# A change to a kernel

A Trainium2 kernel in raw Bass. Each change is traced through the code before it is run; then its result is given, and at the end why.

## The inputs

From the reference program:

~~~python
kernel_name = 'mk_vit_tower_postln_d1_tok_img768_r4_eac02f'
~~~

The reference program's inputs, by name, type and shape:

~~~text
x: float32 [16, 96, 96, 3]
L0_tok_W: float32 [768, 192]
L0_tok_b: float32 [192]
L0_attn_w_qkv: float32 [2304, 192]
L0_attn_w_out: float32 [192, 768]
L0_attn_b_out: float32 [192]
L0_attn_scale: float32 [12]
L0_ffn_Wr: float32 [192, 8]
L0_ffn_br: float32 [8]
L0_ffn_Wgu: float32 [8, 192, 384]
L0_ffn_bgu: float32 [8, 384]
L0_ffn_Wd: float32 [8, 192, 192]
L0_ffn_bd: float32 [8, 192]
~~~

## The kernel

This version passes the check below. Parts that the changes do not touch are left out, as marked.

~~~python
import math
import concourse.bass as bass
from concourse import mybir
from contextlib import ExitStack
D = 192
DA, DB = 128, 64
PD, NC = 768, 6
B, SEQ = 16, 36
T = B * SEQ
TH = T // 2
H, DH = 12, 64
NP = H // 2
E, FI = 8, 192
NPAIR = E // 2
NT = 3 * NPAIR
IMG = 3
GRP = IMG * SEQ
SIZES = [GRP] * (B // IMG) + [SEQ * (B % IMG)] * (B % IMG > 0)
OFFS = [GRP * g for g in range(len(SIZES))]
NG = len(SIZES)
NU = 2 * NG
TSIZES = [GRP, GRP, GRP, 124, 128]
TOFFS = [0, GRP, 2 * GRP, 3 * GRP, 3 * GRP + 124]
NTT = len(TSIZES)
LATE = 3
BANK = 512
HB = 3
NE = HB + 1
LN_EPS, NORM_EPS = 1e-5, 1e-8
ALPHA, LIMIT = 1.702, 7.0
GLU_LIMIT = LIMIT / (1.0 + math.exp(-ALPHA * LIMIT))
MASKED = -2.0 ** 126
C_TOKB, C_BOUT, C_SCALE, C_BR, C_BGU, C_IOTA, C_WR, C_BD = 0, 2, 4, 10, 18, 42, 50, 66
C_SMALL = C_BD + D
TD = 96
LAST_LO = 2 * NT - 2
NACT = 6
XW = T + 2 * 128
STG = 6
ACT_RAW = (6, 7)
STGW = 768
def vit_layer(nc, xw_in, w_qkv_a, w_qkv_b, w_out, w_gu_a, w_gu_b, w_down, small, out):
    f32, f32r, bf16, u32 = mybir.dt.float32, mybir.dt.float32r, mybir.dt.bfloat16, mybir.dt.uint32
    ALU = mybir.AluOpType
    ACT = mybir.ActivationFunctionType
    X = mybir.AxisListType.X
    ctx = ExitStack()
    with ctx:
        def sb(name, shape, dt=f32):
            return ctx.enter_context(nc.sbuf_tensor(name, shape, dt))
        def sem(name):
            return ctx.enter_context(nc.semaphore(name))
        def f(ap):
            return ap.bitcast(f32)
# ... lines 55 to 65 left out
        V = reg_x[:, 0:NG * PD].rearrange("p (g n) -> p g n", g=NG)
        reg_q = sb("reg_q", [128, 2 * NP * T])
        qk = reg_q[:, :].rearrange("p (m n) -> p m n", m=2 * NP)
        glu = reg_q[:, 0:1152].rearrange("p (s n) -> p s n", s=4)
        upw = reg_q[:, 1152:2304].rearrange("p (s n) -> p s n", s=4)
# ... lines 71 to 78 left out
        PT = reg_p[:, 12 * GRP:24 * GRP].rearrange("p (k n) -> p k n", k=2)
# ... lines 80 to 108 left out
        mask_r = sb("mask_r", [128, HB * GRP], bf16)
        inv_scale = sb("inv_scale", [128, NP])
        bup1 = sb("bup1", [128, NT])
        tbo = sb("tbo", [128, 2])
        small_eps = sb("small_eps", [128, 1])
        warm = sb("warm", [128, 1])
        half = sb("half", [128, 1])
        euler = sb("euler", [128, 1])
        mx_r = sb("mx_r", [128, 2, 6], f32r)
        psum_e = sb("psum_e", [128, 2, 6])
        rinv = sb("rinv", [128, 2, 6])
        stats = sb("stats", [128, 6])
        mv = sb("mv", [128, 2])
        var_e = sb("var_e", [128, 1])
        rstd = sb("rstd", [128, 1])
        lg = sb("lg", [128, 8])
        top = sb("top", [128, 8])
        top_i = sb("top_i", [128, 8], u32)
        rt = sb("rt", [128, 8])
        far = sb("far", [128, 2, 8])
        p2 = sb("p2", [128, 2])
        w2 = sb("w2", [128, 3, 128])
        ps = ctx.enter_context(nc.psum_tensor("ps", [128, 8, BANK], f32))
        def halves(bank):
            return ps[:, bank:bank + 2, 0:TH]
        def two(ap):
            return ap.rearrange("p (a n) -> p a n", a=2)
        def probabilities(u):
            return (Pr[:, 0], Pr[:, 1], Pr2)[u % 3]
        def o_tiles(g):
            if g < LATE:
                return oT[:, g % 2, :, 0:SIZES[g]]
            o = OFFS[g] - OFFS[LATE]
            return qk[:, NP:2 * NP, o:o + SIZES[g]]
        def o_stationary(i, m):
            if i < LATE:
                return oT[:, i % 2, m, 0:TSIZES[i]]
            o = TOFFS[i] - TOFFS[LATE]
            return qk[:, NP + m, o:o + TSIZES[i]]
        W_BATCH = [(0, 1, 2), (3, 4)]
        s_x = [sem(f"s_x{i}") for i in range(NC)]
        s_piece = [sem(f"s_piece{i}") for i in range(17)]
        (s_small, s_wo, s_out, s_rows, s_onehot, s_rawa) = [
            sem(n) for n in ("s_small", "s_wo", "s_out", "s_rows", "s_onehot", "s_rawa")]
        (s_filler, s_fill, s_sel, s_const, s_smprep, s_smhi, s_xhi, s_xlo, s_whi, s_wlod, s_wlop, s_tok, s_hthi, s_htlo, s_hb,
         s_qk, s_sq, s_raw, s_ssq, s_ssk, s_fold, s_root, s_eps0, s_rec0, s_r0, s_nln, s_r, s_v, s_vev, s_qn, s_kn0, s_kn,
         s_s, s_mx, s_sub, s_e, s_sum, s_rinv, s_p, s_pt, s_ptev, s_pv, s_oev, s_op,
         s_st, s_mv, s_ve, s_rstd, s_h1, s_ht, s_h1hi, s_h1lo, s_lgm, s_lg, s_top, s_gap, s_ti, s_idx, s_egap,
         s_rs, s_p1, s_far, s_p2, s_w2, s_wt, s_w2hi, s_w2lo,
         s_gm, s_um, s_bm, s_glu, s_u, s_b, s_act, s_ahi, s_alo, s_alod, s_dn, s_z, s_zd, s_zt, s_zs,
         s_zst, s_zmv, s_zve, s_zrstd, s_znb, s_zr1, s_znb1, s_res) = [
            sem(n) for n in (
                "s_filler s_fill s_sel s_const s_smprep s_smhi s_xhi s_xlo s_whi s_wlod s_wlop s_tok s_hthi s_htlo s_hb "
                "s_qk s_sq s_raw s_ssq s_ssk s_fold s_root s_eps0 s_rec0 s_r0 s_nln s_r s_v s_vev s_qn s_kn0 s_kn "
                "s_s s_mx s_sub s_e s_sum s_rinv s_p s_pt s_ptev s_pv s_oev s_op "
                "s_st s_mv s_ve s_rstd s_h1 s_ht s_h1hi s_h1lo s_lgm s_lg s_top s_gap s_ti s_idx s_egap "
                "s_rs s_p1 s_far s_p2 s_w2 s_wt s_w2hi s_w2lo "
                "s_gm s_um s_bm s_glu s_u s_b s_act s_ahi s_alo s_alod s_dn s_z s_zd s_zt s_zs "
                "s_zst s_zmv s_zve s_zrstd s_znb s_zr1 s_znb1 s_res").split()]
        pieces = []
        for s in range(3):
            pieces.append([(w_qkv_a[s], 0, 128)])
            pieces.append([(w_qkv_b[s], 0, 64), (w_qkv_b[s], 64, 128)])
        P_GU = [(6, 7), (8, 9), (11, 12), (14, 15)]
        P_WD = [10, 13, 16]
        for i in range(NPAIR):
            pieces.append([(w_gu_a[i], 0, 128)])
            pieces.append([(w_gu_b[i], 0, 64), (w_gu_b[i], 64, 128)])
            if i >= 1:
                pieces.append([(w_down[i - 1], 0, 128)])
        def raw_piece(k):
            return stage[:, k % STG, :]
        def arrival(k):
            return s_piece[k], 16 * len(pieces[k])
        def gu_place(s):
            return (s + 3) % NPAIR
        def piece_dst(k):
            if k < 6:
                return wqkv[:, k // 2, k % 2]
            s = [i for i in range(NPAIR) if k in P_GU[i]][0]
            return wgu[:, gu_place(s), P_GU[s].index(k)]
        def lo_done(k):
            return (s_wlod, k + 1) if k < 2 else (s_wlop, w_count(k))
        def w_count(k):
            return k - 1 + sum(1 for i in P_WD if i <= k)
        uses = [("qk", m) for m in range(10)] + [("sum", 0), ("qk", 10), ("qk", 11), ("v", 0), ("v", 1), ("sum", 1)]
        uses += [("v", g) for g in range(2, NG)]
        slot = {use: 2 * (n % 4) for n, use in enumerate(uses)}
        def slot_read(use):
            n = uses.index(use)
            if n < 4:
                return None
            kind, j = uses[n - 4]
            if kind == "qk" and j in ACT_RAW:
                return s_rawa, j - ACT_RAW[0] + 1
            if kind == "qk" and j > ACT_RAW[-1]:
                return s_raw, j + 1 - len(ACT_RAW)
            return {"qk": s_raw, "sum": s_root, "v": s_vev}[kind], j + 1
        def s_bank(u):
            return 2 * (u % 2)
        O_BANK = 6
        L_BANK, HT_COL, LG_COL = 7, 0, 480
        ACC = 4
        B_BANK = O_BANK
        def lg_col(g):
            return LG_COL + 8 * (g == NTT - 1)
        def ht_bank(g):
            return O_BANK if g < 2 else L_BANK
        def wt_bank(b):
            return (O_BANK, L_BANK)[b]
        def place(n):
            return n if n < Z0_AT else n + 1
        Z0_AT = NT + 4
        def e_bank(n):
            return 2 * (place(n) % 2)
        Z_BANK0 = 2 * (Z0_AT % 2)
        Z_BANKS1 = (2, 3, L_BANK)
        def z_place(a, i):
            return (Z_BANK0 + i // 2, D * (i % 2)) if a == 0 else (Z_BANKS1[i], 0)
        block = ctx.enter_context(nc.Block())
        @block.sync
        def _(sp):
            for c in range(NC):
                sp.dma_start(xs[:, c], xw_in[c]).then_inc(s_x[c], 16)
            sp.dma_start(sm[:, :], small).then_inc(s_small, 16)
            for k in range(len(pieces)):
                if k >= STG:
                    sp.wait_ge(*lo_done(k - STG))
                for src, p0, p1 in pieces[k]:
                    sp.dma_start(raw_piece(k)[p0:p1, :], src).then_inc(s_piece[k], 16)
                if k == 5:
                    sp.dma_start(wout[:, :, :], w_out).then_inc(s_wo, 16)
            for j in range(6):
                sp.wait_ge(s_res, j + 1)
                sp.dma_start(out[TD * j:TD * j + TD, :], res[0:TD, j, :]).then_inc(s_out, 16)
            sp.wait_ge(s_out, 16 * 6)
        @block.gpsimd
        def _(pool):
            nc.gpsimd.memset(filler, 0.0).then_inc(s_filler, 1)
            for t, value in ((ident[:, :], 0.0), (fold[:, :], 0.0), (mask_lf, 0.0),
                             (half[:, :], -0.5), (euler[:, :], math.e), (w2[:, :, :], 0.0), (mask_rf, MASKED)):
                nc.gpsimd.memset(t, value).then_inc(s_fill, 1)
            pool.wait_ge(s_fill, 7)
            def fill(ap, base, pattern, value, n):
                pool.wait_ge(s_sel, n)
                nc.gpsimd.affine_select(out=ap, in_=ap, compare_op=ALU.not_equal, fill=value, base=base,
                                        pattern=pattern, channel_multiplier=1).then_inc(s_sel, 1)
            nc.gpsimd.affine_select(out=ident[:, :], in_=ident[:, :], compare_op=ALU.not_equal, fill=1.0, base=0,
                                    pattern=[[-1, 128]], channel_multiplier=1).then_inc(s_sel, 1)
            fold3 = fold[:, :].rearrange("p (a n) -> p a n", a=2)
            fill(fold3, 0, [[0, 2], [-1, 64]], 1.0, 1)
            fill(fold3, -64, [[0, 2], [-1, 64]], 1.0, 2)
            for i in range(2):
                fill(mask_lf.rearrange("p (a n) -> p a n", a=IMG), -64 * i, [[-1, IMG], [0, SEQ]], 1.0, 3 + 2 * i)
                fill(mask_rf.rearrange("p (h a n) -> p h a n", h=HB, a=IMG), -64 * i, [[0, HB], [-1, IMG], [0, SEQ]],
                     0.0, 4 + 2 * i)
            def w_lo(k):
                pool.wait_ge(*arrival(k))
                pool.wait_ge(s_whi, k + 1)
                raw = raw_piece(k)
                if k in P_WD:
                    c = 4 * P_WD.index(k)
                    raw = raw.rearrange("p (c n) -> p c n", c=4)
                    nc.gpsimd.tensor_tensor(wd[:, c:c + 4, 256:384], raw[:, :, 0:DA], f(wd[:, c:c + 4, 0:DA]),
                                            ALU.subtract).then_inc(s_wlop, 1)
                    nc.gpsimd.tensor_tensor(wd[:, c:c + 4, 192:256], raw[:, :, DA:D], f(wd[:, c:c + 4, 128:192]),
                                            ALU.subtract).then_inc(s_wlop, 1)
                else:
                    dst = piece_dst(k)
                    if k >= 8:
                        pool.wait_ge(s_v, NG)
                    nc.gpsimd.tensor_tensor(dst[:, 1, :], raw, f(dst[:, 0, :]), ALU.subtract).then_inc(s_wlop, 1)
            def add_square(m):
                pool.wait_ge(s_sq, m + 1)
                if m > 7:
                    pool.wait_ge(s_ssk, m - 7)
                nc.gpsimd.tensor_tensor(ss[:, 1], ss[:, 1], sq[:, m % 3], ALU.add).then_inc(s_ssk, 1)
# ... lines 286 to 289 left out
            def k_norm(g):
                n, o = SIZES[g], OFFS[g]
                kk = qk[:, NP:2 * NP, o:o + n]
                if g == 1:
                    pool.wait_ge(s_r, 2)
                    pool.wait_ge(s_raw, 12 - len(ACT_RAW))
                    pool.wait_ge(s_rawa, len(ACT_RAW))
                nc.gpsimd.tensor_tensor(kk, kk, rnorm[:, 1:2, o:o + n].to_broadcast([128, NP, n]),
                                        ALU.mult).then_inc(s_kn, 1)
            def probs(u):
                n = SIZES[u // 2]
                pool.wait_ge(s_rinv, u + 1)
                pp = probabilities(u)[0:n, 0:6 * n].rearrange("p (h j) -> p h j", h=6)
                nc.gpsimd.tensor_tensor(pp, pp, rinv[0:n, u % 2, :].unsqueeze(2).to_broadcast([n, 6, n]),
                                        ALU.mult).then_inc(s_p, 1)
            def root(g, n, ve, done):
                pool.wait_ge(ve, g + 1)
                nc.gpsimd.tensor_tensor(rstd[0:n, :], var_e[0:n, :], half[0:n, :], ALU.pow).then_inc(done, 1)
            def gap_exp(g):
                n = TSIZES[g]
                pool.wait_ge(s_gap, g + 1)
                nc.gpsimd.tensor_tensor(rt[0:n, 3:4], euler[0:n, :], rt[0:n, 2:3], ALU.pow).then_inc(s_egap, 1)
            def z_root_tile(i):
                pool.wait_ge(s_zve, 2 + i)
                nc.gpsimd.tensor_tensor(zrstd[0:TD, 1, i:i + 1], zvar[0:TD, 1, i:i + 1], half[0:TD, :], ALU.pow)\
                    .then_inc(s_zr1, 1)
            def z_root():
                pool.wait_ge(s_zve, 1)
                nc.gpsimd.tensor_tensor(zrstd[0:TD, 0, :], zvar[0:TD, 0, :], half[0:TD, :].to_broadcast([TD, 3]),
                                        ALU.pow).then_inc(s_zrstd, 1)
            def act_lo(n):
                pool.wait_ge(s_ahi, n + 1)
                nc.gpsimd.tensor_tensor(acts[:, n % NACT, 1], act_f[:, n % 4], f(acts[:, n % NACT, 0]),
                                        ALU.subtract).then_inc(s_alo, 1)
# ... lines 324 to 356 left out
            for n in range(7, LAST_LO):
                act_lo(n)
                if n == NT + 8:
                    z_root()
            for i in range(3):
                z_root_tile(i)
        @block.scalar
        def _(act):
            def x_hi(c):
                act.wait_ge(s_x[c], 16)
                nc.scalar.activation(xw[:, c, 0, :], xs[:, c, :], ACT.Copy).then_inc(s_xhi, 1)
            def w_hi(k):
                act.wait_ge(*arrival(k))
                raw = raw_piece(k)
                if k in P_WD:
                    c = 4 * P_WD.index(k)
                    dst = wd[:, c:c + 4, 0:D]
                    raw = raw.rearrange("p (c n) -> p c n", c=4)
                else:
                    dst = piece_dst(k)[:, 0, :]
                    if k >= 8:
                        act.wait_ge(s_v, NG)
                nc.scalar.activation(dst, raw, ACT.Copy).then_inc(s_whi, 1)
            for c in range(1, NC):
                x_hi(c)
            w_hi(0)
            act.wait_ge(s_small, 16)
            nc.scalar.activation(small_hi[:, :], sm[:, C_WR:C_SMALL], ACT.Copy).then_inc(s_smhi, 1)
            w_hi(1)
            for t in range(2):
                act.wait_ge(s_tok, t + 1)
                nc.scalar.activation(two(hT[:, t]), halves(4 + 2 * t), ACT.Identity,
                                     bias=sm[:, C_TOKB + t:C_TOKB + t + 1]).then_inc(s_hthi, 1)
            def h_bias(t):
                act.wait_ge(s_htlo, t + 1)
                act.wait_ge(s_smprep, 4)
                nc.scalar.activation(two(hb[:, t]), halves(4 + 2 * t), ACT.Identity,
                                     bias=tbo[:, t:t + 1]).then_inc(s_hb, 1)
            h_bias(0)
            h_bias(1)
            def square(m):
                act.wait_ge(s_qk, m + 1)
                if 4 <= m % NP:
                    act.wait_ge(s_ssk if m >= NP else s_ssq, m % NP - 3)
                elif m > NP:
                    act.wait_ge(s_ssq, 5)
                dst = ss[:, m // NP] if m % NP == 0 else sq[:, m % 3]
                nc.scalar.activation(two(dst), halves(slot["qk", m]), ACT.Square).then_inc(s_sq, 1)
            def raw(m):
                nc.scalar.activation(two(qk[:, m]), halves(slot["qk", m]), ACT.Copy).then_inc(s_rawa, 1)
            def root(t):
                act.wait_ge(s_fold, t + 1)
                nc.scalar.activation(two(rnorm[:, t]), halves(slot["sum", t]), ACT.Sqrt).then_inc(s_root, 1)
            def first_root(t):
                act.wait_ge(s_rec0, t + 1)
                nc.scalar.activation(rnorm[:, t, 0:GRP], rnorm[:, t, 0:GRP], ACT.Sqrt).then_inc(s_r0, 1)
            def norm_ln(t):
                act.wait_ge(s_root, t + 1)
                nc.scalar.activation(rnorm[:, t, GRP:T], rnorm[:, t, GRP:T], ACT.Ln, bias=small_eps[:, :])\
                    .then_inc(s_nln, 1)
            def norm_exp(t):
                act.wait_ge(s_nln, t + 1)
                nc.scalar.activation(rnorm[:, t, GRP:T], rnorm[:, t, GRP:T], ACT.Exp, scale=-0.5).then_inc(s_r, 1)
            def v_evac(g):
                n = SIZES[g]
                act.wait_ge(s_v, g + 1)
                if g >= 1:
                    act.wait_ge(s_vev, g)
                nc.scalar.activation(V[0:n, g].rearrange("p (a n) -> p a n", a=2),
                                     ps[0:n, slot["v", g]:slot["v", g] + 2, 0:PD // 2], ACT.Copy).then_inc(s_vev, 1)
            w_hi(2)
            for m in range(10):
                square(m)
                if m in ACT_RAW:
                    raw(m)
                if m in (0, 1, 2, 3, 4):
                    w_hi(m + 3)
            nc.scalar.activation(warm[:, :], sm[:, C_SCALE:C_SCALE + 1], ACT.Sqrt)
            act.wait_ge(s_const, 1)
            root(0)
            square(10)
            square(11)
            first_root(0)
            v_evac(0)
            v_evac(1)
            root(1)
            first_root(1)
            v_evac(2)
            nc.scalar.preload_act_table_set("natural_log_exp_and_others")
            norm_ln(0)
            norm_ln(1)
            norm_exp(0)
            norm_exp(1)
            def exps(u):
                n = SIZES[u // 2]
                act.wait_ge(s_mx, u + 1)
                if u >= 3:
                    act.wait_ge(s_pt, u - 2)
                b = s_bank(u)
                for h in range(HB):
                    nc.scalar.activation(probabilities(u)[0:n, h * n:(h + 1) * n], ps[0:n, b, h * n:(h + 1) * n],
                                         ACT.Exp, bias=f(mx_r[0:n, u % 2, h:h + 1])).then_inc(s_e, 1)
                act.wait_ge(s_sub, u + 1)
                nc.scalar.activation(probabilities(u)[0:n, HB * n:6 * n], ps[0:n, b + 1, 0:HB * n], ACT.Exp)\
                    .then_inc(s_e, 1)
            def pt_evac(u):
                n = SIZES[u // 2]
                act.wait_ge(s_pt, u + 1)
                if u >= 2:
                    act.wait_ge(s_pv, u - 1)
                nc.scalar.activation(PT[0:n, u % 2, 0:6 * n].rearrange("p (b n) -> p b n", b=2),
                                     ps[0:n, 4:6, 0:HB * n], ACT.Copy).then_inc(s_ptev, 1)
            def o_evac(u):
                g, j = divmod(u, 2)
                n = SIZES[g]
                act.wait_ge(s_pv, u + 1)
                if g == 2:
                    act.wait_ge(s_op, 1)
                nc.scalar.activation(o_tiles(g)[:, 3 * j:3 * j + 3, :],
                                     ps[:, O_BANK, 0:HB * n].rearrange("p (m n) -> p m n", m=3), ACT.Copy)\
                    .then_inc(s_oev, 1)
            def h1_evac(g):
                n, o = TSIZES[g], TOFFS[g]
                act.wait_ge(s_ht, g + 1)
                nc.scalar.activation(h1T[:, 0:2, o:o + n],
                                     ps[:, ht_bank(g), HT_COL:HT_COL + 2 * n].rearrange("p (k n) -> p k n", k=2),
                                     ACT.Copy).then_inc(s_h1hi, 1)
            def choose(g):
                n = TSIZES[g]
                iota = sm[0:n, C_IOTA:C_IOTA + 8]
                act.wait_ge(s_ti, g + 1)
                if g >= 1:
                    act.wait_ge(s_w2, 2 * g)
                nc.scalar.activation(rt[0:n, 0:2], top_i[0:n, 0:2], ACT.Copy).then_inc(s_idx, 1)
                act.wait_ge(s_idx, g + 1)
                for j in range(2):
                    nc.scalar.activation(far[0:n, j, :], iota, ACT.Abs, bias=rt[0:n, j:j + 1], scale=-1.0)\
                        .then_inc(s_far, 1)
                act.wait_ge(s_p1, g + 1)
                nc.scalar.activation(p2[0:n, :], rt[0:n, 4:6], ACT.Copy, scale=rt[0:n, 3:4]).then_inc(s_p2, 1)
                act.wait_ge(s_far, 2 * g + 2)
                act.wait_ge(s_p2, g + 1)
                if g >= 3:
                    act.wait_ge(s_wt, g - 2)
                for j, prob in enumerate((rt[0:n, 4:6], p2[0:n, :])):
                    nc.scalar.activation(w2[0:n, g % 3, 0:64].rearrange("p (a e) -> p a e", a=2)[:, :, 8 * j:8 * j + 8],
                                         far[0:n, j:j + 1, :].to_broadcast([n, 2, 8]), ACT.Relu,
                                         bias=prob[:, 0:1], scale=prob[:, 1:2]).then_inc(s_w2, 1)
            def w2_hi(b):
                first, last = W_BATCH[b][0], W_BATCH[b][-1]
                o, n = TOFFS[first], TOFFS[last] + TSIZES[last] - TOFFS[first]
                act.wait_ge(s_wt, last + 1)
                nc.scalar.activation(w2T[:, o:o + n], ps[:, wt_bank(b), 0:n], ACT.Copy).then_inc(s_w2hi, 1)
            def expert(n):
                c = n % NT
                cg = C_BGU + 6 * (c // 3) + c % 3
                act.wait_ge(s_gm, n + 1)
                if n >= 4:
                    act.wait_ge(s_act, n - 3)
                nc.scalar.activation(glu[:, n % 4], ps[:, e_bank(n), 0:TH], ACT.Gelu_apprx_sigmoid,
                                     bias=sm[:, cg:cg + 1]).then_inc(s_glu, 1)
            def act_hi(n):
                act.wait_ge(s_act, n + 1)
                if n >= NACT:
                    act.wait_ge(s_dn, n - NACT + 1)
                nc.scalar.activation(acts[:, n % NACT, 0], act_f[:, n % 4], ACT.Copy).then_inc(s_ahi, 1)
            def z_scale(i):
                act.wait_ge(s_zrstd, 1)
                act.wait_ge(s_znb, 1)
                nc.scalar.activation(res[0:TD, i, :], zs[0:TD, i, :], ACT.Identity, bias=znb[0:TD, i:i + 1],
                                     scale=zrstd[0:TD, 0, i:i + 1]).then_inc(s_res, 1)
            def z_copy(a):
                act.wait_ge(s_dn, NT * (a + 1))
                if a == 1:
                    act.wait_ge(s_zt, 1)
                nc.scalar.activation(zT[:, 0], ps[:, ACC, 0:TH], ACT.Copy).then_inc(s_z, 1)
            def z_evac():
                act.wait_ge(s_zt, 1)
                nc.scalar.activation(zs[0:TD, 0:2, :], ps[0:TD, Z_BANK0, 0:2 * D].rearrange("p (i n) -> p i n", i=2),
                                     ACT.Copy).then_inc(s_zs, 1)
                nc.scalar.activation(zs[0:TD, 2, :], ps[0:TD, Z_BANK0 + 1, 0:D], ACT.Copy).then_inc(s_zs, 1)
            def z_scale_first():
                act.wait_ge(s_znb1, 1)
                nc.scalar.activation(res[0:TD, 3, :], ps[0:TD, Z_BANKS1[0], 0:D], ACT.Identity, bias=znb1[0:TD, :],
                                     scale=zrstd[0:TD, 1, 0:1]).then_inc(s_res, 1)
            for k in range(0, NU):
# ... lines 543 to 545 left out
                if k == 0:
                    v_evac(4)
                if k in (3, 5, 7):
                    w_hi({3: 9, 5: 10, 7: 11}[k])
# ... lines 550 to 561 left out
                if k == 2:
                    v_evac(5)
                if k == 1:
                    w_hi(8)
# ... lines 566 to 616 left out
        def _(dve):
            def x_lo(c):
                dve.wait_ge(s_x[c], 16)
                dve.wait_ge(s_xhi, c)
                nc.vector.tensor_tensor(xw[:, c, 1, :], xs[:, c, :], f(xw[:, c, 0, :]), ALU.subtract).then_inc(s_xlo, 1)
            def w_lo(k):
                dve.wait_ge(*arrival(k))
                dve.wait_ge(s_whi, k + 1)
                dst = piece_dst(k)
                nc.vector.tensor_tensor(dst[:, 1, :], raw_piece(k), f(dst[:, 0, :]), ALU.subtract).then_inc(s_wlod, 1)
# ... lines 627 to 653 left out
            def raw(m):
                dve.wait_ge(s_sq, m + 1)
                if m < NP:
                    nc.vector.tensor_scalar(two(qk[:, m]), halves(slot["qk", m]), inv_scale[:, m:m + 1], None,
                                            ALU.mult).then_inc(s_raw, 1)
                else:
                    nc.vector.tensor_copy(two(qk[:, m]), halves(slot["qk", m])).then_inc(s_raw, 1)
            def add_square_k(m):
                dve.wait_ge(s_ssk, m - 7)
                nc.vector.tensor_tensor(ss[:, 1], ss[:, 1], sq[:, m % 3], ALU.add).then_inc(s_ssk, 1)
            def add_square(m):
                if m > 1:
                    dve.wait_ge(s_ssq, m - 1)
                nc.vector.tensor_tensor(ss[:, 0], ss[:, 0], sq[:, m % 3], ALU.add).then_inc(s_ssq, 1)
            def first_norm(t):
                dve.wait_ge(s_root, t + 1)
                nc.vector.tensor_scalar_add(rnorm[:, t, 0:GRP], rnorm[:, t, 0:GRP], NORM_EPS).then_inc(s_eps0, 1)
                dve.wait_ge(s_eps0, t + 1)
                nc.vector.reciprocal(rnorm[:, t, 0:GRP], rnorm[:, t, 0:GRP]).then_inc(s_rec0, 1)
            def q_norm(g):
                n, o = SIZES[g], OFFS[g]
                qq = qk[:, 0:NP, o:o + n]
                if g == 0:
                    dve.wait_ge(s_r0, 1)
                    dve.wait_ge(s_raw, NP)
                elif g == 1:
                    dve.wait_ge(s_r, 1)
                nc.vector.tensor_tensor(qq, qq, rnorm[:, 0:1, o:o + n].to_broadcast([128, NP, n]),
                                        ALU.mult).then_inc(s_qn, 1)
            def v_evac(g):
                n = SIZES[g]
                dve.wait_ge(s_v, g + 1)
                dve.wait_ge(s_vev, g)
                nc.vector.tensor_copy(V[0:n, g].rearrange("p (a n) -> p a n", a=2),
                                      ps[0:n, slot["v", g]:slot["v", g] + 2, 0:PD // 2]).then_inc(s_vev, 1)
            def first_k():
                kk = qk[:, NP:2 * NP, 0:GRP]
                dve.wait_ge(s_r0, 2)
                dve.wait_ge(s_raw, 12 - len(ACT_RAW))
                dve.wait_ge(s_rawa, len(ACT_RAW))
                nc.vector.tensor_tensor(kk, kk, rnorm[:, 1:2, 0:GRP].to_broadcast([128, NP, GRP]),
                                        ALU.mult).then_inc(s_kn0, 1)
# ... lines 696 to 710 left out
            first_k()
            v_evac(3)
            def row_max(u):
                n = SIZES[u // 2]
                dve.wait_ge(s_s, u + 1)
                if u >= 2:
                    dve.wait_ge(s_e, NE * (u - 1))
                b = s_bank(u)
                nc.vector.reduce_max(mx_r[0:n, u % 2, :].rearrange("p (b h) -> p b h", b=2),
                                     ps[0:n, b:b + 2, 0:HB * n].rearrange("p b (h j) -> p b h j", h=HB),
                                     X, negate=True).then_inc(s_mx, 1)
# ... lines 722 to 731 left out
            def statistics(g, src, st_done, mv_done, ve_done):
                n = src.shape[0]
                nc.vector.bn_stats(stats[0:n, :], src).then_inc(st_done, 1)
                dve.wait_ge(st_done, g + 1)
                nc.vector.bn_aggr(mv[0:n, :], stats[0:n, :]).then_inc(mv_done, 1)
                dve.wait_ge(mv_done, g + 1)
                nc.vector.tensor_scalar_add(var_e[0:n, :], mv[0:n, 1:2], LN_EPS).then_inc(ve_done, 1)
            def ln1_stats(g):
                n = TSIZES[g]
                dve.wait_ge(s_op, g + 1)
                if g >= 1:
                    dve.wait_ge(s_h1, 2 * g)
                statistics(g, ps[0:n, L_BANK, 0:D], s_st, s_mv, s_ve)
# ... lines 745 to 753 left out
            def h1_lo(g):
                n, o = TSIZES[g], TOFFS[g]
                dve.wait_ge(s_h1hi, g + 1)
                nc.vector.tensor_tensor(h1T[:, 2, o:o + n], ps[:, ht_bank(g), HT_COL:HT_COL + n], f(h1T[:, 0, o:o + n]),
                                        ALU.subtract).then_inc(s_h1lo, 1)
                nc.vector.tensor_tensor(h1T[up, 1, o:o + n], ps[up, ht_bank(g), HT_COL + n:HT_COL + 2 * n],
                                        f(h1T[up, 1, o:o + n]), ALU.subtract).then_inc(s_h1lo, 1)
            def read_logits(g):
                n = TSIZES[g]
                dve.wait_ge(s_lgm, g + 1 if g < LATE else NTT)
                if g >= 1:
                    dve.wait_ge(s_ti, g)
                nc.vector.tensor_tensor(lg[0:n, :], ps[0:n, ht_bank(g), lg_col(g):lg_col(g) + 8], sm[0:n, C_BR:C_BR + 8],
                                        ALU.add).then_inc(s_lg, 1)
# ... lines 768 to 777 left out
            def router_weights(g):
                n = TSIZES[g]
                dve.wait_ge(s_egap, g + 1)
                nc.vector.tensor_scalar(rt[0:n, 6:7], rt[0:n, 3:4], 1.0, None, ALU.add).then_inc(s_rs, 1)
                nc.vector.tensor_scalar(rt[0:n, 7:8], rt[0:n, 3:4], -1.0, -1.0, ALU.mult, ALU.add).then_inc(s_rs, 1)
                dve.wait_ge(s_rs, 2 * g + 2)
                nc.vector.reciprocal(rt[0:n, 4:6], rt[0:n, 6:8]).then_inc(s_p1, 1)
            def w2_lo(b):
                first, last = W_BATCH[b][0], W_BATCH[b][-1]
                o, n = TOFFS[first], TOFFS[last] + TSIZES[last] - TOFFS[first]
                dve.wait_ge(s_w2hi, b + 1)
                nc.vector.tensor_tensor(w2T[32:48, o:o + n], ps[32:48, wt_bank(b), 0:n],
                                        f(w2T[32:48, o:o + n]), ALU.subtract).then_inc(s_w2lo, 1)
            def up_in(n):
                c = n % NT
                dve.wait_ge(s_um, n + 1)
                if n >= 4:
                    dve.wait_ge(s_act, n - 3)
                nc.vector.tensor_scalar(upw[:, n % 4], ps[:, e_bank(n) + 1, 0:TH], bup1[:, c:c + 1], LIMIT + 1,
                                        ALU.add, ALU.min).then_inc(s_u, 1)
            def weigh(n):
                dve.wait_ge(s_bm, n + 1)
                dve.wait_ge(s_u, n + 1)
                nc.vector.scalar_tensor_tensor(out=upw[:, n % 4], in0=upw[:, n % 4], scalar=1.0 - LIMIT,
                                               in1=ps[:, B_BANK, 0:TH], op0=ALU.max, op1=ALU.mult).then_inc(s_b, 1)
            def expert_in(n):
                up_in(n)
                weigh(n)
                expert_act(n)
            def expert_act(n):
                dve.wait_ge(s_glu, n + 1)
                dve.wait_ge(s_b, n + 1)
                if n >= 4:
                    dve.wait_ge(s_alo, min(n - 3, LAST_LO))
                nc.vector.scalar_tensor_tensor(out=act_f[:, n % 4], in0=glu[:, n % 4], scalar=GLU_LIMIT,
                                               in1=upw[:, n % 4], op0=ALU.min, op1=ALU.mult).then_inc(s_act, 1)
            def act_lo(n):
                dve.wait_ge(s_ahi, n + 1)
                nc.vector.tensor_tensor(acts[:, n % NACT, 1], act_f[:, n % 4], f(acts[:, n % NACT, 0]),
                                        ALU.subtract).then_inc(s_alod, 1)
            def z_tail(a):
                dve.wait_ge(s_dn, NT * (a + 1))
                if a == 1:
                    dve.wait_ge(s_zt, 1)
                nc.vector.tensor_copy(zT[:, 1], ps[:, ACC + 1, 0:TH]).then_inc(s_zd, 1)
            def z_tile(a, i):
                if a == 0:
                    return zs[0:TD, i, :]
                return ps[0:TD, Z_BANKS1[i], 0:D]
            def ln2_stats(a, i):
                if a == 0:
                    dve.wait_ge(s_zs, 2)
                else:
                    dve.wait_ge(s_zt, i + 2)
                nc.vector.bn_stats(zstats[0:TD, i, :], z_tile(a, i)).then_inc(s_zst, 1)
                dve.wait_ge(s_zst, 3 * a + i + 1)
                nc.vector.bn_aggr(zmv[0:TD, a, i, :], zstats[0:TD, i, :]).then_inc(s_zmv, 1)
            def ln2_var():
                dve.wait_ge(s_zmv, 3)
                nc.vector.tensor_scalar_add(zvar[0:TD, 0, :], zmv[0:TD, 0, :, 1], LN_EPS).then_inc(s_zve, 1)
            def ln2_var_tile(i):
                dve.wait_ge(s_zmv, 4 + i)
                nc.vector.tensor_scalar_add(zvar[0:TD, 1, i:i + 1], zmv[0:TD, 1, i, 1:2], LN_EPS).then_inc(s_zve, 1)
            def ln2_bias_first():
                dve.wait_ge(s_zr1, 1)
                nc.vector.scalar_tensor_tensor(out=znb1[0:TD, :], in0=zmv[0:TD, 1, 0, 0:1], scalar=-1.0,
                                               in1=zrstd[0:TD, 1, 0:1], op0=ALU.mult, op1=ALU.mult).then_inc(s_znb1, 1)
            def ln2_scale(i):
                dve.wait_ge(s_zr1, i + 1)
                dve.wait_ge(s_res, 3 + i)
                nc.vector.tensor_scalar(res[0:TD, 3 + i, :], z_tile(1, i), zmv[0:TD, 1, i, 0:1],
                                        zrstd[0:TD, 1, i:i + 1], ALU.subtract, ALU.mult).then_inc(s_res, 1)
# ... lines 850 to 949 left out
        def _(pe):
            mm = nc.tensor.matmul
            def keep_warm(n):
                for _ in range(n):
                    mm(ps[:, 3, :], filler[:, 0:128], filler, start=True, stop=True)
# ... lines 955 to 969 left out
                for t in range(2):
                    for wx, px in ((hi, lo), (lo, hi)):
                        for a in range(2):
                            last = mm(ps[:, 4 + 2 * t + a, 0:TH], wx[:, T + 128 * t:T + 128 * t + 128],
                                      px[:, TH * a:TH * a + TH], start=False,
                                      stop=(c == NC - 1 and wx is lo))
                    if c == NC - 1:
                        last.then_inc(s_tok, 1)
            def wide(bank, w_a, w_b, x, a):
                cols = slice(TH * a, TH * a + TH)
                out_ap = ps[:, bank, 0:TH]
                mm(out_ap, w_a(0), x[:, 0, cols], start=True, stop=False)
                mm(out_ap, w_a(1), x[:, 0, cols], start=False, stop=False)
                mm(out_ap, w_a(0), x[:, 2, cols], start=False, stop=False)
                mm(out_ap, w_b(0), x[:, 1, cols], start=False, stop=False)
                return mm(out_ap, w_b(1), x[:, 1, cols], start=False, stop=True)
            def first_units():
                wa, wb = wqkv[:, 0, 0], wqkv[:, 0, 1]
                def step(w, x, start=False):
                    for m in range(2):
                        for a in range(2):
                            mm(ps[:, slot["qk", m] + a, 0:TH], w[:, 128 * m:128 * m + 128],
                                      x[:, TH * a:TH * a + TH], start=start, stop=False)
                pe.wait_ge(s_whi, 1)
                pe.wait_ge(s_hthi, 1)
                step(wa[:, 0], hT[:, 0], start=True)
                pe.wait_ge(s_wlod, 1)
                step(wa[:, 1], hT[:, 0])
                pe.wait_ge(s_htlo, 1)
                step(wa[:, 0], hT[:, 2])
                pe.wait_ge(s_wlod, 2)
                pe.wait_ge(s_htlo, 2)
                for m in range(2):
                    for k in range(2):
                        for a in range(2):
                            last = mm(ps[:, slot["qk", m] + a, 0:TH], wb[:, k, 128 * m:128 * m + 128],
                                      hT[:, 1, TH * a:TH * a + TH], start=False, stop=(k == 1))
                    last.then_inc(s_qk, 1)
            def qk_unit(m):
                s, p = divmod(m, NP)
                cols = slice(128 * p, 128 * p + 128)
                if m == NP:
                    pe.wait_ge(*lo_done(3))
                if m in (2, 3):
                    pe.wait_ge(s_hb, m - 1)
                if slot_read(("qk", m)):
                    pe.wait_ge(*slot_read(("qk", m)))
                for a in range(2):
                    last = wide(slot["qk", m] + a, lambda k: wqkv[:, s, 0, k, cols],
                                lambda k: wqkv[:, s, 1, k, cols], hT, a)
                last.then_inc(s_qk, 1)
            def norm_sum(t):
                pe.wait_ge(s_sel, 7)
                pe.wait_ge(s_ssk if t else s_ssq, 5)
                pe.wait_ge(*slot_read(("sum", t)))
                for a in range(2):
                    last = mm(ps[:, slot["sum", t] + a, 0:TH], fold[:, :], ss[:, t, TH * a:TH * a + TH],
                              start=True, stop=True)
                last.then_inc(s_fold, 1)
            def v_proj(g, sides=(0, 1)):
                n, o = SIZES[g], OFFS[g]
                if g == 0:
                    pe.wait_ge(*lo_done(5))
                if 0 in sides:
                    pe.wait_ge(*slot_read(("v", g)))
                tok = slice(o, o + n)
                for a in sides:
                    cols = slice(PD // 2 * a, PD // 2 * (a + 1))
                    out_ap = ps[0:n, slot["v", g] + a, 0:PD // 2]
                    mm(out_ap, hT[:, 0, tok], wqkv[:, 2, 0, 0, cols], start=True, stop=False)
                    mm(out_ap, hT[:, 0, tok], wqkv[:, 2, 0, 1, cols], start=False, stop=False)
                    mm(out_ap, hT[:, 2, tok], wqkv[:, 2, 0, 0, cols], start=False, stop=False)
                    mm(out_ap, hT[:, 1, tok], wqkv[:, 2, 1, 0, cols], start=False, stop=False)
                    last = mm(out_ap, hT[:, 1, tok], wqkv[:, 2, 1, 1, cols], start=False, stop=True)
                if 1 in sides:
                    last.then_inc(s_v, 1)
            keep_warm(2)
            first_units()
            for m in range(2, 10):
                qk_unit(m)
            norm_sum(0)
            qk_unit(10)
            qk_unit(11)
            v_proj(0)
            v_proj(1)
            norm_sum(1)
            v_proj(2)
            v_proj(3)
            def scores(u):
                g, j = divmod(u, 2)
                n, o = SIZES[g], OFFS[g]
                b = s_bank(u)
                if u == 0:
                    pe.wait_ge(s_const, 1)
                if u < 2:
                    pe.wait_ge(s_vev, u + 3)
                else:
                    pe.wait_ge(s_e, NE * (u - 1))
                for i in range(2):
                    r = slice(64 * i, 64 * i + 64)
                    mm(ps[0:n, b + i, 0:HB * n], mask_l[r, 0:n],
                       mask_r[r, :].rearrange("p (h j) -> p h j", h=HB)[:, :, 0:n], start=True, stop=False,
                       skip_group_check=True)
                pe.wait_ge(s_qn, g + 1)
                if g == 0:
                    pe.wait_ge(s_kn0, 1)
                else:
                    pe.wait_ge(s_kn, g)
                for m in range(3):
                    for i in range(2):
                        r = slice(64 * i, 64 * i + 64)
                        last = mm(ps[0:n, b + i, m * n:(m + 1) * n], qk[r, 3 * j + m, o:o + n],
                                  qk[r, NP + 3 * j + m, o:o + n], start=False, stop=(i == 0 and m == 2),
                                  skip_group_check=True)
                last.then_inc(s_s, 1)
            def subtract_max(u):
                n = SIZES[u // 2]
                b = s_bank(u)
                pe.wait_ge(s_mx, u + 1)
                mm(ps[0:n, b + 1, 0:HB * n], ident_r[0:n, 0:n],
                   mx_r[0:n, u % 2, HB:2 * HB].unsqueeze(2).to_broadcast([n, HB, n]),
                   start=False, stop=True, skip_group_check=True).then_inc(s_sub, 1)
            def p_transpose(u):
                n = SIZES[u // 2]
                if u == 0:
                    pe.wait_ge(s_vev, NG - 1)
                else:
                    pe.wait_ge(s_ptev, u)
                pe.wait_ge(s_p, u + 1)
                for i in range(2):
                    for m in range(3):
                        last = nc.tensor.transpose(ps[0:n, 4 + i, m * n:(m + 1) * n],
                                                   probabilities(u)[0:n, (3 * i + m) * n:(3 * i + m + 1) * n], ident[0:n, 0:n])
                last.then_inc(s_pt, 1)
            def weighted(u):
                g, j = divmod(u, 2)
                n = SIZES[g]
                pe.wait_ge(s_ptev, u + 1)
                if u == 0:
                    pe.wait_ge(s_vev, NG)
                else:
                    pe.wait_ge(s_oev, u)
                if u in (4, 6):
                    pe.wait_ge(s_h1lo, u - 2)
                if u in (5, 7):
                    pe.wait_ge(s_lg, (u - 3) // 2)
                for m in range(3):
                    for i in range(2):
                        c = 128 * (3 * j + m) + 64 * i
                        last = mm(ps[64 * i:64 * i + 64, O_BANK, m * n:(m + 1) * n], V[0:n, g, c:c + 64],
                                  PT[0:n, u % 2, (3 * i + m) * n:(3 * i + m + 1) * n], start=True, stop=True)
                last.then_inc(s_pv, 1)
            def project(g):
                n, o = TSIZES[g], TOFFS[g]
                pe.wait_ge(s_oev, (2, 4, 6, 10, 12)[g])
                if g == 0:
                    pe.wait_ge(s_wo, 16)
                    pe.wait_ge(s_hb, 2)
                else:
                    pe.wait_ge(s_h1, 2 * g)
                if g == 3:
                    pe.wait_ge(s_lg, 3)
                if g == 4:
                    pe.wait_ge(s_h1lo, 8)
                tok = slice(o, o + n)
                for m in range(NP):
                    mm(ps[0:n, L_BANK, 0:D], o_stationary(g, m), wout[:, m, :], start=(m == 0), stop=False,
                       skip_group_check=True)
                mm(ps[0:n, L_BANK, 0:DA], hb[:, 0, tok], ident[:, :], start=False, stop=False, skip_group_check=True)
                mm(ps[0:n, L_BANK, DA:D], hb[:, 1, tok], ident[:, 0:DB], start=False, stop=True,
                   skip_group_check=True).then_inc(s_op, 1)
            def h1_transpose(g):
                n = TSIZES[g]
                if g < 2:
                    pe.wait_ge(s_oev, 2 * g + 4)
                pe.wait_ge(s_h1, 2 * g + 2)
                nc.tensor.transpose(ps[:, ht_bank(g), HT_COL:HT_COL + n], h1[0:n, g % 2, 0:DA], ident[0:n, 0:n])
                nc.tensor.transpose(ps[:, ht_bank(g), HT_COL + n:HT_COL + 2 * n], h1[0:n, g % 2, DA:D + DB],
                                    ident[0:n, 0:n]).then_inc(s_ht, 1)
            def logits(g):
# ... lines 1150 to 1170 left out
                        .then_inc(s_wt, 1)
            def gate_up(n, parts=(0, 1)):
                a, c = divmod(n, NT)
                s, k = divmod(c, 3)
                b = e_bank(n)
                if n < 2 and 0 in parts:
                    pe.wait_ge(s_e, NE * (NU - 1 + n))
                    pe.wait_ge(s_h1lo, 6)
                if n == NT:
                    pe.wait_ge(s_h1lo, 2 * NTT)
                if a == 0 and k == 0 and 0 in parts:
                    pe.wait_ge(*lo_done(P_GU[s][1]))
                back = [q for q in range(2 * NT) if place(q) == place(n) - 2]
                if place(n) - 2 == Z0_AT:
                    pe.wait_ge(s_zs, 2)
                for u in parts:
                    if back:
                        pe.wait_ge((s_glu, s_u)[u], back[0] + 1)
                    part = slice(384 * u + 128 * k, 384 * u + 128 * k + 128)
                    last = wide(b + u, lambda j: wgu[:, gu_place(s), 0, j, part],
                                lambda j: wgu[:, gu_place(s), 1, j, part], h1T, a)
                    last.then_inc((s_gm, s_um)[u], 1)
            def spread(n):
                a, c = divmod(n, NT)
                s, k = divmod(c, 3)
                if n == 0:
                    pe.wait_ge(s_onehot, 1)
                    pe.wait_ge(s_oev, NU)
                    pe.wait_ge(s_w2lo, 1)
                else:
                    pe.wait_ge(s_b, n)
                if n == NT:
                    pe.wait_ge(s_w2lo, 2)
                first = 256 * s + (0, 128, 64)[k]
                mm(ps[:, B_BANK, 0:TH], onehot[:, first:first + 128], w2T[:, TH * a:TH * a + TH], start=True, stop=True)\
                    .then_inc(s_bm, 1)
            def expert(n):
                gate_up(n)
                spread(n)
            def residual(a):
                if a == 0:
                    pe.wait_ge(s_ptev, NU)
                    pe.wait_ge(s_w2lo, 1)
                else:
                    pe.wait_ge(s_w2lo, 2)
                    pe.wait_ge(s_z, 1)
                    pe.wait_ge(s_zd, 1)
                cols = slice(TH * a, TH * a + TH)
                mm(ps[:, ACC, 0:TH], ident_r[:, :], h1T[:, 0, cols], start=True, stop=False, skip_group_check=True)
                mm(ps[:, ACC, 0:TH], ident_r[:, :], h1T[:, 2, cols], start=False, stop=False, skip_group_check=True)
                mm(ps[:, ACC + 1, 0:TH], ident_r[:, :], h1T[:, 1, cols], start=True, stop=False, skip_group_check=True)
                for part in (bd_hi, bd_lo):
                    mm(ps[:, ACC, 0:TH], part[:, 0:DA], w2T[:, cols], start=False, stop=False, skip_group_check=True)
                    mm(ps[0:64, ACC + 1, 0:TH], part[:, DA:D], w2T[:, cols], start=False, stop=False,
                       skip_group_check=True)
            def down(n):
                a, c = divmod(n, NT)
                if a == 0 and c % 4 == 0:
                    pe.wait_ge(*lo_done(P_WD[c // 4]))
                pe.wait_ge(s_ahi, n + 1)
                hi, lo = acts[:, n % NACT, 0], acts[:, n % NACT, 1]
                end = c == NT - 1
                mm(ps[:, ACC, 0:TH], wd[:, c, 0:DA], hi, start=False, stop=False, skip_group_check=True)
                mm(ps[:, ACC, 0:TH], wd[:, c, 256:384], hi, start=False, stop=False, skip_group_check=True)
                mm(ps[:, ACC + 1, 0:TH], wd[:, c, 128:256], hi, start=False, stop=False, skip_group_check=True)
                pe.wait_ge(*((s_alo, n + 1) if n < LAST_LO else (s_alod, n + 1 - LAST_LO)))
                mm(ps[:, ACC, 0:TH], wd[:, c, 0:DA], lo, start=False, stop=end, skip_group_check=True)
                mm(ps[0:64, ACC + 1, 0:TH], wd[:, c, 128:192], lo, start=False, stop=end, skip_group_check=True)\
                    .then_inc(s_dn, 1)
            def z_tiles(a):
                pe.wait_ge(s_z, a + 1)
                pe.wait_ge(s_zd, a + 1)
                if a == 0:
                    pe.wait_ge(s_glu, Z0_AT - 1)
                    pe.wait_ge(s_u, Z0_AT - 1)
                else:
                    pe.wait_ge(s_glu, 2 * NT)
                    pe.wait_ge(s_u, 2 * NT)
                for i in range(3):
                    b, o = z_place(a, i)
                    tok = slice(TD * i, TD * i + TD)
                    nc.tensor.transpose(ps[0:TD, b, o:o + DA], zT[:, 0, tok], ident[:, :])
                    last = mm(ps[0:TD, b, o + DA:o + D], zT[:, 1, tok], fold[:, 0:DB], start=True, stop=True)
                    if a == 1 or i == 2:
                        last.then_inc(s_zt, 1)
            scores(0)
            v_proj(4)
            for k in range(0, NU):
                subtract_max(k)
                if k == 3:
                    p_transpose(1)
                if k + 1 < NU:
                    scores(k + 1)
                if k < 2:
                    v_proj(5, (k,))
                if k == 10:
                    h1_transpose(2)
                if k == 11:
                    logits(2)
                    gate_up(0, (0,))
                if k >= 3:
                    weighted(k - 3)
                if k >= 2 and k != 3:
                    p_transpose(k - 2)
                if k in (6, 8):
                    h1_transpose(k // 2 - 3)
                if k in (4, 6, 8):
                    project(k // 2 - 2)
                if k in (7, 9):
                    logits(k // 2 - 3)
            gate_up(0, (1,))
            gate_up(1, (0,))
            weighted(9)
            p_transpose(10)
            gate_up(1, (1,))
            project(3)
            weighted(10)
            p_transpose(11)
            gate_up(2)
            weighted(11)
            h1_transpose(3)
            w_transpose(0)
            gate_up(3)
            spread(0)
            residual(0)
            spread(1)
            project(4)
            spread(2)
            down(0)
            gate_up(4)
            spread(3)
            down(1)
            gate_up(5)
            spread(4)
            down(2)
            h1_transpose(4)
            gate_up(6)
            spread(5)
            down(3)
            gate_up(7)
            spread(6)
            logits(3)
            logits(4)
            gate_up(8)
            spread(7)
            down(4)
            gate_up(9)
            spread(8)
            down(5)
            down(6)
            for n in range(10, 2 * NT):
                if n == NT + 4:
                    residual(1)
                    spread(n - 1)
                    z_tiles(0)
                gate_up(n)
                spread(n - 1 if n < NT + 4 else n)
                if n == 11:
                    w_transpose(1)
                if n < NT + 3:
                    down(n - 3)
                elif n > NT + 3:
                    down(n - 4)
            for n in range(2 * NT - 4, 2 * NT):
                down(n)
            z_tiles(1)
def kernel(x, L0_tok_W, L0_tok_b, L0_attn_w_qkv, L0_attn_w_out, L0_attn_b_out, L0_attn_scale, L0_ffn_Wr, L0_ffn_br,
           L0_ffn_Wgu, L0_ffn_bgu, L0_ffn_Wd, L0_ffn_bd):
    import numpy as np
    import concourse.bacc as bacc
    from concourse.bass_utils import run_bass_kernel_spmd
    def arr(a):
        return np.asarray(a)
# ... lines 1344 to 1349 left out
    def tiles(a):
        lead = a.shape[0]
        a = a.reshape(lead, NPAIR, 2, 2, FI)
        full = a[..., :DA].transpose(0, 1, 3, 2, 4).reshape(lead, NPAIR, 2, 2 * DA)
        rest = a[..., DA:].transpose(0, 1, 3, 2, 4).reshape(lead, NPAIR, 2, 2 * DB)
        return np.concatenate([full, rest], axis=3).reshape(lead, NPAIR, 6 * 128)
# ... lines 1356 to 1376 left out
    for name, a in ins.items():
        arrays[name] = np.ascontiguousarray(a)
        aps.append(nc.dram_tensor(name, a.shape, mybir.dt.float32, kind="ExternalInput").ap())
    out = nc.dram_tensor("out", (T, D), mybir.dt.float32, kind="ExternalOutput").ap()
# ... lines 1381 to 1384 left out
~~~

## The check

Each version is built for the chip and then run in the instruction-level simulator with its race detector on. The run must end, and the outputs must be finite and agree with the reference within bounds. A version can fail by a data race, a semaphore race, a deadlock, NaN or inf, wrong values, a read of memory that it has not written, or a refusal by the build. The simulator fills memory that was never written with NaN and refuses most reads of bytes that still belong to an earlier tile. The race detector takes semaphore waits and drains, with what follows from them, as order. Queue order serves between TensorE's matmuls and transposes, except in the row-tile case below; on another engine it does not order a compute instruction's write after an earlier compute instruction's read, whatever the distance. It also counts as data races, when nothing orders them, two engines on one PSUM bank and 32-partition quadrant, reads included; two matmuls from different row tiles of one tiling mode into one bank and quadrant; and two Pool instructions in which different Q7 cores both read or both write the same 16 partitions, the cores being counted from each operand's start partition. A wait on an engine's compute instruction covers its earlier compute instructions. Most reads of SBUF or PSUM bytes last written under another tensor's name are refused, padding included.

## Change 1, to the kernel above

~~~diff
--- before.py
+++ after.py
@@ -191,8 +191,8 @@
             return (s_wlod, k + 1) if k < 2 else (s_wlop, w_count(k))
         def w_count(k):
             return k - 1 + sum(1 for i in P_WD if i <= k)
-        uses = [("qk", m) for m in range(10)] + [("sum", 0), ("qk", 10), ("qk", 11), ("v", 0), ("v", 1), ("sum", 1)]
-        uses += [("v", g) for g in range(2, NG)]
+        uses = [("qk", m) for m in range(10)] + [("sum", 0), ("qk", 10), ("qk", 11), ("v", 0), ("v", 1), ("v", 2), ("sum", 1)]
+        uses += [("v", g) for g in range(3, NG)]
         slot = {use: 2 * (n % 4) for n, use in enumerate(uses)}
         def slot_read(use):
             n = uses.index(use)
@@ -439,9 +439,9 @@
             first_root(0)
             v_evac(0)
             v_evac(1)
+            v_evac(2)
             root(1)
             first_root(1)
-            v_evac(2)
             nc.scalar.preload_act_table_set("natural_log_exp_and_others")
             norm_ln(0)
             norm_ln(1)
@@ -1052,8 +1052,8 @@
             qk_unit(11)
             v_proj(0)
             v_proj(1)
+            v_proj(2)
             norm_sum(1)
-            v_proj(2)
             v_proj(3)
             def scores(u):
                 g, j = divmod(u, 2)
~~~

### Trace

1. The hunks.
- Hunk 1 swaps `("v", 2)` and `("sum", 1)` in `uses`. This touches `slot`, `slot_read`, banks 0,1 and 6,7, and waits on `s_raw`, `s_root`, `s_vev`.
- Hunk 2 moves ScalarE `v_evac(2)` ahead of `root(1)` and `first_root(1)`. It touches `V[:, 2]`, `rnorm[:, 1]`, `s_v`, `s_vev`, `s_root`, `s_r0`.
- Hunk 3 moves TensorE `v_proj(2)` ahead of `norm_sum(1)`. It touches `s_v`, `s_fold`.

2. Slots. `SIZES` is five 108s and one 36, so `NG` = 6. The slot is `2 * (n % 4)`.
- n=10 sum0: bank 4. n=11 qk10: 6. n=12 qk11: 0. n=13 v0: 2. n=14 v1: 4.
- Before: n=15 sum1: 6, n=16 v2: 0.
- After: n=15 v2: 6, n=16 sum1: 0.
- Unchanged: n=17 v3: 2, n=18 v4: 4, n=19 v5: 6.

3. The waits from `slot_read`, on `uses[n - 4]`.
- v2 (n=15) follows qk10: `s_raw >= 10 + 1 - 2` = 9. DVE `raw` runs for m = 0..5, then 8, 9, 10, so 9 is `raw(10)`. Its `dve.wait_ge(s_sq, m + 1)` covers `square(10)`, so banks 6,7 are free.
- sum1 (n=16) follows qk11: `s_raw >= 10`, which is `raw(11)`, with `square(11)` behind it. Banks 0,1 are free.
- v3 follows v0: `s_vev >= 1`. v4 follows v1: `s_vev >= 2`.
- v5 (n=19) follows v2: `s_vev >= 3`, and ScalarE `v_evac(2)` is the reader of banks 6,7. That closes the reuse.

4. Can the new orders wait in a cycle? TensorE `v_proj(2)` needs `raw(10)`, which needs `square(10)`, earlier on ScalarE than every `v_evac`. ScalarE `v_evac(2)` waits on `s_v >= 3` and `s_vev >= 2`, both reachable. `norm_sum(1)` needs `s_ssk >= 5` and `raw(11)`, fed by squares. `root(1)` follows `s_fold >= 2`; `first_root(1)` follows `s_rec0 >= 2` from `first_norm(1)`. DVE then runs `first_k()` and `v_evac(3)`, which waits on `s_v >= 4` and `s_vev >= 3`. DVE lines 696 to 710 are left out; the printed waits form no cycle.

5. `s_vev` counting. The incrementers are ScalarE for g = 0, 1, 2, DVE for 3, ScalarE for 4, 5. Each waits on `s_vev >= g` first, so value g+1 names one instruction. No semaphore race arises here.

6. The next writer of banks 0,1. No later entry of `uses` takes slot 0; `s_bank(0)` = 0 does. `scores(0)` writes `ps[0:n, b + i, 0:HB * n]`, partitions 0..107, columns 0..323 of banks 0 and 1, with the mask matmuls. Its waits before them are `s_const >= 1` and `pe.wait_ge(s_vev, u + 3)`, so `s_vev >= 3`. In the passing version the last tenant was v2, and value 3 was its evacuation.

7. The last reader of banks 0,1 is now `root(1)`: `activation(two(rnorm[:, t]), halves(slot["sum", t]), ACT.Sqrt)`, reading `ps[:, 0:2, 0:288]` on all 128 partitions. Does anything order it before the mask matmuls of `scores(0)`?
- `s_vev >= 3` is met by `v_evac(2)`, which hunk 2 places before `root(1)`, so it covers nothing later.
- The TensorE instructions between are `norm_sum(1)` and `v_proj(3)`; the latter waits only on `s_vev >= 1`.
- `s_const >= 1` is awaited by ScalarE before `root(0)`, so its increment cannot depend on `root(1)`.
- `pe.wait_ge(s_kn0, 1)` does imply `root(1)` through `first_k`, `s_r0 >= 2`, `s_rec0`, `s_root >= 2`, but it stands after the two mask matmuls. `s_qn >= 1` also comes later.
- The only TensorE wait on `s_root` for sum1 came from `slot_read(("v", 5))`; it is now a `s_vev` wait.

So the mask matmuls overwrite the folded k sums with no order against the read in `root(1)`, on the same bytes (partitions 0..107, columns 0..287). The Trainium skill, PSUM — Partial Sum Buffer, states that a TensorE write and a ScalarE read on one bank and quadrant at once collide, and that the hardware does not arbitrate.

8. Remaining places. `scores(1)` writes banks 2,3 after `s_vev >= 4`, DVE `v_evac(3)`, the reader of v3. The write of `V[:, 2]` into `reg_x` now comes earlier; what else lives in `reg_x` is in left-out lines 55 to 65. `norm_ln(1)` still waits on `s_root >= 2`. No tensor, shape or operand kind is new, so the build has nothing fresh to judge.

9. Weighing. Steps 3 to 5 close. Step 7 leaves a write after a read with no semaphore path, which holds on every schedule, because the detector judges by waits. If the mask lands first, `root(1)` takes the square root of `MASKED`, a negative value, and NaN could follow; that depends on timing and comes after the unordered access. The forecast is a data race on banks 0,1 between `root(1)` and the mask matmuls of `scores(0)`.

Verdict before the run: it fails with a data race (chance of passing: 3 in 100).

### Result

The version failed with a data race.

~~~text
PsumBankConflict: PSUM bank conflict (core 0): Activation READ(ps) and the earlier PE WRITE(ps) both use PSUM bank 0, partitions 0-31, and nothing orders them: the earlier instruction is PE instruction #239 and engine Activation is only synchronized with PE instructions through #228.
Prior Instruction I-1706 :  PE Matmult wait:S[s_vev]>=3 out=[dt.float32@ps_set:[[4096, 108], [1, 324]]] in=[dt.bfloat16@mask_r_set:[[324, 64], [1, 324]], dt.bfloat16@mask_l_set:[[108, 64], [1, 108]]] start_tensor_calc=True stop_tensor_calc=False tile_size=(64, 128) tile_position=(0, 0) 
Current Instruction I-398 : ACT Activation wait:S[s_fold]>=2 out=[dt.float32@rnorm_set+576:[[1152, 128], [1, 576]]] in=[dt.float32@ps_set:[[4096, 128], [512, 2], [1, 288]], 0, 1, 0] func=ActivationFunctionType.Sqrt  update:S[s_root]++1
~~~

## Trying a fix

Step 7 found this fault. The current instruction I-398 is `root(1)` (`s_fold` >= 2, `Sqrt`); the prior I-1706 is the first mask matmul of `scores(0)`, on bank 0 behind `s_vev` >= 3. Activation knows PE only through #228, before #239. The repair must order the matmul after the read.

~~~diff
--- before.py
+++ after.py
@@ -1062,4 +1062,5 @@
                 if u == 0:
                     pe.wait_ge(s_const, 1)
+                    pe.wait_ge(s_root, 2)
                 if u < 2:
                     pe.wait_ge(s_vev, u + 3)
~~~

Value 2 of `s_root` is posted by `root(1)` itself, so its read of banks 0 and 1 ends before either mask matmul. `root(1)` needs only `norm_sum(1)` and earlier ScalarE work, none of it behind `scores(0)`, so no cycle appears. No count changes. Banks 2 to 7 keep waits on their last readers. The remaining risk is an overlap of `V[:, 2]` in the left-out layout of `reg_x`, though `v_evac(2)` already preceded the reported read. Chance of passing: 93 in 100.

The patched version passed the check.

The run confirms that the wait on `s_root` closes the reported conflict and that no other fault shows in the check; the patched version was not run on a chip. The patch cures the fault and keeps all three hunks. It gives up the overlap of the two mask matmuls with `root(1)`. The score matmuls already waited for that root through `s_kn0`, and `v_proj(4)` stands behind them. On the printed waits, taking back hunk 2 alone would also order the pair, since `v_evac(2)` would follow `root(1)` on ScalarE and `s_vev >= 3` would then cover its read; that version was not run.

## Why change 1 failed

The rule comes from the check and from the Trainium skill, PSUM — Partial Sum Buffer: two engines must be kept apart per bank and quadrant, and the hardware does not arbitrate.

In the passing kernel the k sums sat in banks 6,7, and `v_proj(5)` waited for their reader through `slot_read`.

A chip would be exposed too, depending on timing (not run): an overlap raises `PSUM_COLLISION` with wrong reads, and an earlier write replaces the sums with mask values.

The trace in hindsight. Step 7 decided it, on the slots of step 2 and the writer found in step 6.

The message shows the mask matmul running first, and the conflict was reported at the read; the NaN raised in step 9 was not seen in a run.

Step 3 took the order of the DVE `raw` calls from left-out lines, step 4 rested on left-out DVE lines, and step 8 left `reg_x` open. The patched version keeps the same early `v_evac(2)` and `v_proj(2)`, so those doubts are closed for the check. No second fault showed.

To carry over. When a reordering changes which result occupies a PSUM slot last, find the next writer of its banks, also outside the slot list, and check that its waits still order it after the last reader of the new last tenant, directly or through other waits.
